# A change to a kernel

A Trainium2 kernel in raw Bass for eight cores. Each change is traced through the code before it is run; then its result is given, and at the end why.

## The inputs

From the reference program:

~~~python
kernel_name = 'mk_prb_d2_jaxref_1024_1f14f0'
~~~

The reference program's inputs, by name, type and shape, before any split over the cores:

~~~text
L0_attn_x: float32 [16, 2048, 1024]
L0_attn_Wq: float32 [1024, 1024]
L0_attn_Wk: float32 [1024, 1024]
L0_attn_Wv: float32 [1024, 1024]
L0_attn_Wg: float32 [1024, 1024]
L0_attn_bg: float32 [1024]
L0_attn_Wo: float32 [1024, 1024]
L0_ffn_W1: float32 [4096, 1024]
L0_ffn_b1: float32 [4096]
L0_ffn_W2: float32 [1024, 4096]
L0_ffn_b2: float32 [1024]
L1_attn_Wq: float32 [1024, 1024]
L1_attn_Wk: float32 [1024, 1024]
L1_attn_Wv: float32 [1024, 1024]
L1_attn_Wo: float32 [1024, 1024]
L1_attn_xsa_scale: float32 [1]
L1_ffn_W1: float32 [4096, 1024]
L1_ffn_b1: float32 [4096]
L1_ffn_W2: float32 [1024, 4096]
L1_ffn_b2: float32 [1024]
~~~

## The kernel

This version passes the check below. Parts that the changes do not touch are left out, as marked.

~~~python
import os
from contextlib import ExitStack
import numpy as np
import ml_dtypes
import concourse.bass as bass
import concourse.mybir as mybir
from concourse.bass_utils import run_bass_kernel_spmd
F32 = mybir.dt.float32
BF16 = mybir.dt.bfloat16
F8 = mybir.dt.float8e4
AF = mybir.ActivationFunctionType
ALU = mybir.AluOpType
AX = mybir.AxisListType
H = 16
HD = 64
D = 1024
FF = 4096
P = 128
NB = 16
NBB = 8
NF = 8
NT = 32
LN_EPS = 1e-5
XSA_EPS = 1e-8
RND = 12582912.0
W_SHAPES = {
# ... lines 27 to 35 left out
LAID = {"L0_ffn_W1": "rows", "L1_ffn_W1": "rows", "L0_ffn_W2": "cols", "L1_ffn_W2": "cols",
        "L1_attn_Wk": "rows", "L1_attn_Wv": "rows", "L1_attn_Wq": "rows", "L1_attn_Wo": "rows"}
ATTN1 = ("L1_attn_Wk", "L1_attn_Wv", "L1_attn_Wq", "L1_attn_Wo")
def _consts():
    bf = ml_dtypes.bfloat16
    blk = np.zeros((P, P), dtype=np.float32)
    blk[:64, :64] = 1.0
    blk[64:, 64:] = 1.0
    return {
        "c_ident": np.eye(P, dtype=np.float32).astype(bf),
        "c_mask": np.triu(np.ones((P, P), dtype=np.float32)).astype(bf),
        "c_blk": blk.astype(bf),
        "c_ones": np.ones((P, P), dtype=np.float32),
        "c_onesb": np.ones((P, 64), dtype=np.float32).astype(bf),
    }
class Eng:
    def __init__(self, e):
        self.e = e
        self.met = {}
    def wait_ge(self, sem, val):
        if val <= 0 or self.met.get(sem.name, 0) >= val:
            return
        self.met[sem.name] = val
        self.e.wait_ge(sem, val)
class Turns:
    def __init__(self):
        self.at = {}
        self.used = 0
    def fill(self, key):
        self.at[key] = len(self.at)
        return self.at[key]
    def take(self, key):
        n = self.at[key]
        assert n == self.used, (key, n, self.used)
        self.used += 1
        return n
class Sems:
    pass
class Ctx:
    pass
def lay_out(k, w):
    if LAID.get(k) == "rows":
        n = w.shape[0] // P
        w = w.reshape(n, P, 8, P).transpose(0, 3, 2, 1).reshape(n, P, D)
    elif LAID.get(k) == "cols":
        w = w.T.reshape(w.shape[1] // P, P, D)
    return np.ascontiguousarray(w)
def dev_shape(k, s):
    return [max(s) // P, P, D] if k in LAID else s
def kernel(**inputs):
    x = np.ascontiguousarray(np.asarray(inputs["L0_attn_x"], dtype=np.float32))
    B, S, Dm = x.shape
    n_cores = 8
    b_loc = B // n_cores
    consts = _consts()
    nc = build_program()
    laid = {k: lay_out(k, np.asarray(inputs[k], dtype=np.float32)) for k in W_SHAPES}
    in_maps = []
    for c in range(n_cores):
        m = {"x_in": x[c * b_loc:(c + 1) * b_loc]}
        for k in W_SHAPES:
            m[k] = laid[k]
        m.update(consts)
        in_maps.append(m)
    res = run_bass_kernel_spmd(nc, in_maps, core_ids=list(range(n_cores)))
    return np.concatenate([r["x_out"] for r in res.results], axis=0)
def build_program():
    nc = bass.Bass("TRN2", target_bir_lowering=False)
    with ExitStack() as stack:
        emit_all(nc, stack)
    return nc
def emit_all(nc, stack):
    K = Ctx()
    S = Sems()
    K.S = S
    K.stack = stack
    K.nc = nc
    K.pe, K.ve, K.se = Eng(nc.tensor), Eng(nc.vector), Eng(nc.scalar)
    K.sp, K.gp = Eng(nc.sync), Eng(nc.gpsimd)
    K.T0, K.T1 = Turns(), Turns()
    K.x_in = nc.dram_tensor("x_in", [2, 2048, D], F32, kind="ExternalInput")
    K.x_out = nc.dram_tensor("x_out", [2, 2048, D], F32, kind="ExternalOutput")
    K.W = {k: nc.dram_tensor(k, dev_shape(k, s), F32, kind="ExternalInput")
           for k, s in W_SHAPES.items()}
    cd = {}
    for k, s, t in (("c_ident", P, BF16), ("c_mask", P, BF16),
                    ("c_blk", P, BF16), ("c_ones", P, F32), ("c_onesb", 64, BF16)):
        cd[k] = nc.dram_tensor(k, [P, s], t, kind="ExternalInput")
    K.s_xn0 = nc.dram_tensor("s_xn0", [NT, P, D], BF16)
    K.s_of = nc.dram_tensor("s_of", [NT, P, D], BF16)
    K.s_xn1 = nc.dram_tensor("s_xn1", [NT, P, D], BF16)
    K.s_q1 = nc.dram_tensor("s_q1", [NT, P, D], BF16)
    K.s_x1 = nc.dram_tensor("s_x1", [NT, P, D], F32)
    K.s_x2 = nc.dram_tensor("s_x2", [NT, P, D], F32)
    K.s_w1t = [nc.dram_tensor(f"s_w1t{i}", [32, P, D], F8) for i in (0, 1)]
    K.s_w2t = [nc.dram_tensor(f"s_w2t{i}", [32, P, D], F8) for i in (0, 1)]
    K.s_wT = {k: nc.dram_tensor("s_" + k + "T", [8, P, D], BF16) for k in ATTN1}
    K.ps = stack.enter_context(nc.psum_tensor("ps", [P, 4096], F32))
    def sb(name, shape, dt):
        return stack.enter_context(nc.sbuf_tensor(name, shape, dt))
    def sem(name):
        return stack.enter_context(nc.semaphore(name))
    K.ident = sb("ident", [P, P], BF16)
    K.mask = sb("mask", [P, P], BF16)
    K.blk = sb("blk", [P, P], BF16)
    K.ones = sb("ones", [P, P], F32)
    K.onesb = sb("onesb", [P, 64], BF16)
    K.epsc = sb("epsc", [P, 1], F32)
    K.nbg = sb("nbg", [P, 8], F32)
    K.b1c0 = sb("b1c0", [P, 32], F32)
    K.sums = sb("sums", [P, 64], F32)
    K.psum2 = sb("psum2", [P, 2], F32)
    K.ws = [sb(f"ws{i}", [P, 2], F32) for i in (0, 1)]
    K.th = sb("th", [P, 2], F32)
    K.thn = sb("thn", [P, 2], F32)
    K.s1all = sb("s1all", [P, NT], F32)
    S.c_ld = sem("c_ld")
    S.ph = sem("ph")
    S.t0, S.t0e = sem("t0_full"), sem("t0_free")
    S.t1, S.t1e = sem("t1_full"), sem("t1_free")
    S.wl = [sem(f"wn_ld{i}") for i in range(3)]
    S.stg = [sem(f"stage_st{i}") for i in range(2)]
    S.p_abs = sem("prep_abs")
    S.p_sum = sem("prep_sum")
    S.p_tern = sem("prep_tern")
    K.phase = 0
    K.wl_val = {}
    K.wl_cnt = [0, 0, 0]
    K.stg_base = [0, 0]
    with nc.allow_non_contiguous_dma(reason="one-time small bias loads"):
        sp = nc.sync
        sp.dma_start(K.ident[:], cd["c_ident"].ap()).then_inc(S.c_ld, 16)
        sp.dma_start(K.mask[:], cd["c_mask"].ap()).then_inc(S.c_ld, 16)
        sp.dma_start(K.blk[:], cd["c_blk"].ap()).then_inc(S.c_ld, 16)
        sp.dma_start(K.ones[:], cd["c_ones"].ap()).then_inc(S.c_ld, 16)
        sp.dma_start(K.onesb[:], cd["c_onesb"].ap()).then_inc(S.c_ld, 16)
        sp.dma_start(K.nbg[:], K.W["L0_attn_bg"].ap().rearrange(
            "(i p) -> p i", p=P)).then_inc(S.c_ld, 16)
        sp.dma_start(K.b1c0[:], K.W["L0_ffn_b1"].ap().rearrange(
            "(i p) -> p i", p=P)).then_inc(S.c_ld, 16)
    K.n_c = 7 * 16
    S.c_rdy = sem("c_rdy")
    K.ve.wait_ge(S.c_ld, K.n_c)
    nc.vector.memset(K.epsc[:], LN_EPS)
    nc.vector.drain()
    nc.vector.tensor_scalar_mul(K.nbg[:], K.nbg[:], -1.0)
    nc.vector.drain().then_inc(S.c_rdy, 1)
    for q in (K.pe, K.se):
        q.wait_ge(S.c_rdy, 1)
    phase1(K)
    end_phase(K)
    phase2(K)
    end_phase(K)
    for bi in (0, 1):
        phase3(K, bi)
        end_phase(K)
    phase4(K)
def end_phase(K):
    K.phase += 1
    S = K.S
    K.nc.tensor.drain().then_inc(S.ph, 1)
    K.nc.vector.drain().then_inc(S.ph, 1)
    K.nc.scalar.drain().then_inc(S.ph, 1)
    K.nc.gpsimd.drain().then_inc(S.ph, 1)
    K.nc.sync.drain().then_inc(S.ph, 1)
    for q in (K.pe, K.ve, K.se, K.sp, K.gp):
        q.wait_ge(S.ph, 5 * K.phase)
def bank(K, b, n=1):
    return K.ps[:, b * 512:(b + n) * 512]
def t16(K, b, dt):
    return K.ps[:, b * 512:(b + 1) * 512].bitcast(dt)
def spread_row(K, dst, row, n, b0, loaded, done):
    K.pe.wait_ge(loaded, 16)
    for i in range(n // 512):
        mm = K.nc.tensor.matmul(bank(K, b0 + i), K.ones[0:1, :], row[:, i * 512:(i + 1) * 512],
                                start=True, stop=True)
    mm.then_inc(done, 1)
    K.ve.wait_ge(done, 1)
    K.nc.vector.tensor_copy(dst, bank(K, b0, n // 512))
def by_tile(ap, t):
    return ap.rearrange("p (t j c) -> p t j c", t=t, j=8)
def prep_buffers(K, sk, tag, nw):
    nc = K.nc
    K.nw = nw
    K.wn = [sk.enter_context(nc.sbuf_tensor(f"wn{tag}{i}", [P, D], F32)) for i in range(nw)]
    K.below = [sk.enter_context(nc.sbuf_tensor(f"below{tag}{i}", [P, D], BF16)) for i in (0, 1)]
    K.tern = [sk.enter_context(nc.sbuf_tensor(f"tern{tag}{i}", [P, D], F8)) for i in (0, 1)]
def prep_load_wn(K, L, n):
    gp, S = K.gp, K.S
    s = n % K.nw
    m = n - K.nw
    if m >= 64:
        gp.wait_ge(S.p_tern, 64 * L + m - 63)
    elif m >= 0:
        gp.wait_ge(S.p_abs, 64 * L + m + 1)
    w = K.W[f"L{L}_ffn_W1" if n % 64 < 32 else f"L{L}_ffn_W2"]
    K.nc.gpsimd.dma_start(K.wn[s][:], w.ap()[n % 32]).then_inc(S.wl[s], 16)
    K.wl_val[(L, n)] = (s, K.wl_cnt[s] + 16)
    K.wl_cnt[s] += 16
def prep_abs(K, L, n):
    s, v = K.wl_val[(L, n)]
    K.se.wait_ge(K.S.wl[s], v)
    K.nc.scalar.activation(K.wn[s][:], K.wn[s][:], AF.Abs,
                           accum_out=K.sums[:, n:n + 1]).then_inc(K.S.p_abs, 1)
def prep_scale_pe(K, L):
    n = K.T0.fill(("scale", L))
    K.pe.wait_ge(K.S.t0e, n)
    K.pe.wait_ge(K.S.p_sum, L + 1)
    K.nc.tensor.matmul(K.ps[:, 6 * 512:6 * 512 + 2], K.ones[:], K.psum2[:],
                       start=True, stop=True).then_inc(K.S.t0, 1)
def prep_scale_ve(K, L):
    ve, S, v = K.ve, K.S, K.nc.vector
    ve.wait_ge(S.p_abs, 64 * (L + 1))
    v.reduce_sum(K.psum2[:, 0:1], K.sums[:, 0:32], axis=AX.X)
    v.reduce_sum(K.psum2[:, 1:2], K.sums[:, 32:64], axis=AX.X)
    v.drain().then_inc(S.p_sum, 1)
    n = K.T0.take(("scale", L))
    ve.wait_ge(S.t0, n + 1)
    v.tensor_scalar(K.ws[L][:], K.ps[:, 6 * 512:6 * 512 + 2], 1.0 / (FF * D),
                    1e-8 if L == 0 else 1e-5, ALU.mult, ALU.max).then_inc(S.t0e, 1)
    v.drain()
    v.tensor_scalar_mul(K.th[:], K.ws[L][:], 0.5)
    v.tensor_scalar_mul(K.thn[:], K.ws[L][:], -0.5)
    v.drain()
def prep_tern(K, L, m):
    ve, S, v = K.ve, K.S, K.nc.vector
    s, val = K.wl_val[(L, 64 + m)]
    c = 0 if m < 32 else 1
    ve.wait_ge(S.wl[s], val)
    v.tensor_scalar(K.below[m % 2][:], K.wn[s][:], K.thn[:, c:c + 1], None, ALU.is_lt)
    v.drain()
    ve.wait_ge(S.stg[m % 2], K.stg_base[m % 2] + 16 * (m // 2))
    v.scalar_tensor_tensor(K.tern[m % 2][:], K.wn[s][:], K.th[:, c:c + 1], K.below[m % 2][:],
                           ALU.is_gt, ALU.subtract, saturate=False).then_inc(S.p_tern, 1)
def prep_store(K, L, m):
    gp, S = K.gp, K.S
    gp.wait_ge(S.p_tern, 64 * L + m + 1)
    dst = K.s_w1t[L].ap()[m] if m < 32 else K.s_w2t[L].ap()[m - 32]
    K.nc.gpsimd.dma_start(dst, K.tern[m % 2][:]).then_inc(S.stg[m % 2], 16)
PREP1 = (0, 2, 4, 6, 8, 11, 12, 15)
def phase1(K):
    S, nc = K.S, K.nc
    with ExitStack() as sk:
        def sb(name, shape, dt):
            return sk.enter_context(nc.sbuf_tensor(name, shape, dt))
        def sem(name):
            return K.stack.enter_context(nc.semaphore(name))
        K.wproj = [sb("w" + c, [P, 8 * D], BF16) for c in "gvkq"]
        K.xt = [sb(f"xt{i}", [P, 2 * D], F32) for i in (0, 1)]
        K.xtok = [sb(f"xtok{i}", [P, D], BF16) for i in (0, 1)]
        K.xnb = [sb(f"xnb{i}", [P, 2 * D], BF16) for i in (0, 1)]
        K.kfm = [sb(f"kfm{i}", [P, 2 * D], BF16) for i in (0, 1)]
        K.qfm = [sb(f"qfm{i}", [P, 2 * D], BF16) for i in (0, 1)]
        K.vtok = [sb(f"vtok{i}", [P, 2 * D], BF16) for i in (0, 1)]
        K.ktok = [sb(f"ktok{i}", [P, 2 * D], BF16) for i in (0, 1)]
        K.G2 = [sb(f"G2{i}", [P, 2 * D], BF16) for i in (0, 1)]
        K.F = sb("F", [P, 2 * D], BF16)
        K.vtfm = sb("vtfm", [P, 2 * D], BF16)
        K.spg = [sb(f"spg{i}", [P, 512], F32) for i in (0, 1)]
        K.cs = [sb(f"cs{i}", [P, 513], F32) for i in (0, 1)]
        K.sm = [sb(f"sm{i}", [P, 4], F32) for i in (0, 1)]
        K.Tb = [sb(f"Tb{i}", [P, 16], F32) for i in (0, 1)]
        K.ees = sb("ees", [P, 16], F32)
        K.EE = [sb(f"EE{i}", [P, 16], F32) for i in (0, 1)]
        K.At = [sb(f"At{i}", [P, D], BF16) for i in (0, 1)]
        K.Wst = sb("Wst", [P, D], BF16)
        K.WT = sb("WT", [P, D], BF16)
        K.of = [sb(f"of{i}", [P, D], BF16) for i in (0, 1)]
        K.bn = sb("bn", [P, 24], F32)
        K.mv = sb("mv", [P, 4], F32)
        K.rl = sb("rl", [P, 2], F32)
        K.rstd = sb("rstd", [P, 2], F32)
        K.nb = sb("nb", [P, 2], F32)
        prep_buffers(K, sk, "a", 3)
        S.x_ld = [sem(f"x_ld{i}") for i in (0, 1)]
        S.xn_st = [sem(f"xn_st{i}") for i in (0, 1)]
        S.of_st = [sem(f"of_st{i}") for i in (0, 1)]
        S.wp_ld = [sem(f"wp_ld{i}") for i in range(4)]
        S.p_grp, S.a_h, S.v_h = sem("proj_done"), sem("proj_act"), sem("proj_ve")
        S.a_sp, S.v_cc, S.a_f = sem("softplus"), sem("gate_cc"), sem("gate_f")
        S.v_ee, S.a_ee = sem("ee_sum"), sem("ee_exp")
        S.v_st, S.a_rs, S.v_nb, S.a_xn = (sem("ln_stats"), sem("ln_rstd"),
                                          sem("ln_nb"), sem("ln_xn"))
        S.p_s, S.v_s = sem("score_done"), sem("score_mask")
        S.p_o, S.v_o = sem("out_done"), sem("out_gate")
        S.p_p, S.v_w = sem("state_done"), sem("state_decay")
        K.pcnt = {}
        n = 0
        for b in range(NB):
            for c in range(2):
                K.pcnt[(b, c)] = n
                if not (b % NBB == NBB - 1 and c == 1):
                    n += 2
        K.pcnt[(NB, 0)] = n
# ... lines 330 to 334 left out
        K.stg_base = [512, 512]
def p1_first(b, c):
    return b % NBB == 0 and c == 0
def p1_last(b, c):
    return b % NBB == NBB - 1 and c == 1
def p1_bank_free(K, n):
    if n < 0:
        return
    b, g = divmod(n, 16)
    if 4 <= g < 8:
        K.pe.wait_ge(K.S.v_h, 4 * b + g - 3)
    else:
        K.pe.wait_ge(K.S.a_h, 12 * b + (g + 1 if g < 4 else g - 3))
def p1_pe(K):
    pe, S, t = K.pe, K.S, K.nc.tensor
# ... lines 350 to 395 left out
def p1_pe_chunk(K, b, c, r):
    pe, S, t = K.pe, K.S, K.nc.tensor
# ... lines 398 to 412 left out
    if r in (2, 4):
# ... lines 414 to 418 left out
        first = p1_first(b, c)
        if not first:
            pe.wait_ge(S.t0e, K.T0.at[("wt", b, 0) if c else ("wt", b - 1, 1)] + 1)
        at = K.At[oh % 2]
        for jj in range(4):
            j = 4 * h + jj
            outs = [bank(K, 4)[par * 64:par * 64 + 64, jj * P:(jj + 1) * P] for par in (0, 1)]
            for par in (0, 1):
                hc = c * D + j * P + par * 64
                mm = t.matmul(outs[par], K.vtok[b % 2][:, hc:hc + 64],
                              at[:, par * 512 + jj * P:par * 512 + (jj + 1) * P],
                              start=True, stop=first, skip_group_check=True)
            if not first:
                for par in (0, 1):
                    hc = j * P + par * 64
# ... lines 434 to 436 left out
        mm.then_inc(S.p_o, 1)
    if r in (4, 5) and not p1_last(b, c):
        h = r - 4
        pc = K.pcnt[(b, c)] + h
# ... lines 441 to 443 left out
        for jj in range(4):
            j = 4 * h + jj
            o = bank(K, 5)[:, jj * P:(jj + 1) * P]
            if not first:
                t.matmul(o, K.ident[:], K.Wst[:, j * P:(j + 1) * P], start=True, stop=False)
            mm = t.matmul(o, K.vtok[b % 2][:, c * D + j * P:c * D + (j + 1) * P],
                          K.ktok[b % 2][:, c * D + j * P:c * D + (j + 1) * P],
                          start=first, stop=True)
        mm.then_inc(S.p_p, 1)
    if r == 6 and not p1_last(b, c):
        k = K.T0.fill(("wt", b, c))
        pe.wait_ge(S.t0e, k)
# ... lines 456 to 461 left out
    S, g = K.S, K.nc.gpsimd
# ... lines 463 to 473 left out
def p1_se(K):
    se, S, a = K.se, K.S, K.nc.scalar
    for it in range(-1, NB + 1):
        for g in range(16):
# ... lines 478 to 540 left out
            if 0 <= it < 8 and g % 2 == 0:
                prep_abs(K, 0, 8 * it + g // 2)
def p1_ve(K):
    ve, S, v = K.ve, K.S, K.nc.vector
# ... lines 545 to 548 left out
    for it in range(-1, NB + 1):
        lb = it + 1
        for g in range(16):
# ... lines 552 to 584 left out
            if it == 8 and g == 0:
                prep_scale_ve(K, 0)
                prep_tern(K, 0, 0)
            if 8 <= it < NB and g in PREP1:
                m = 8 * (it - 8) + PREP1.index(g) + 1
                if m < 64:
                    prep_tern(K, 0, m)
def p1_ve_gate(K, it, g):
    ve, S, v = K.ve, K.S, K.nc.vector
# ... lines 594 to 596 left out
    v.drain()
    v.tensor_tensor(sm[:], cs[:, 0:385:128], cs[:, 128:513:128], ALU.add)
    v.tensor_tensor(T[:, 4 * g:4 * g + 4], cs[:, 128:513:128], cs[:, 0:385:128], ALU.subtract)
    v.drain()
    v.scalar_tensor_tensor(
        sp.ap().rearrange("p (q t) -> p q t", q=4),
        sm.ap().unsqueeze(2).broadcast_to([P, 4, P]), -0.5,
        cs[:, 1:513].rearrange("p (q t) -> p q t", q=4),
        ALU.mult, ALU.add).then_inc(S.v_cc, 1)
    if g == 3:
        ve.wait_ge(S.a_ee, it)
        Tp = K.Tb[(it + 1) % 2]
        v.tensor_tensor(K.ees[:, 0:8], T[:, 0:16:2], T[:, 1:16:2], ALU.add)
        v.tensor_tensor(K.ees[:, 8:16], Tp[:, 1:16:2], T[:, 0:16:2], ALU.add)
        v.drain().then_inc(S.v_ee, 1)
def p1_ve_chunk(K, b, c, r):
    ve, S, v = K.ve, K.S, K.nc.vector
    ck = 2 * b + c
    if r in (0, 2):
        sh = 2 * ck + r // 2
        ve.wait_ge(S.p_s, sh + 1)
        ve.wait_ge(S.p_o, sh - 1)
        v.tensor_tensor(K.At[sh % 2].ap().rearrange("p (h t) -> p h t", h=8),
                        bank(K, 2, 2).rearrange("p (h t) -> p h t", h=8),
                        K.mask.ap().unsqueeze(1).broadcast_to([P, 8, P]),
                        ALU.mult).then_inc(S.v_s, 1)
    if r in (2, 4):
        h = (r - 2) // 2
        oh = 2 * ck + h
        ve.wait_ge(S.p_o, oh + 1)
        ve.wait_ge(S.a_f, 8 * (b + 1))
        ve.wait_ge(S.of_st[ck % 2], 16 * (ck // 2))
        g2 = K.G2[b % 2].ap().rearrange("p (j t) -> p j t", j=8)
        v.tensor_tensor(K.of[ck % 2][:, h * 512:(h + 1) * 512].rearrange("p (j t) -> p j t", j=4),
                        bank(K, 4).rearrange("p (j t) -> p j t", j=4),
                        g2[:, 4 * h:4 * h + 4, c * P:(c + 1) * P],
                        ALU.mult).then_inc(S.v_o, 1)
    if r in (4, 5) and not p1_last(b, c):
        h = r - 4
        ve.wait_ge(S.p_p, K.pcnt[(b, c)] + h + 1)
        ve.wait_ge(S.a_ee, b + 1 + c)
        ee = K.EE[(b + c) % 2]
        v.tensor_tensor(K.Wst[:, h * 512:(h + 1) * 512].rearrange("p (j t) -> p j t", j=4),
                        bank(K, 5).rearrange("p (j t) -> p j t", j=4),
                        ee[:, 8 * c + 4 * h:8 * c + 4 * h + 4].unsqueeze(2).broadcast_to([P, 4, P]),
                        ALU.mult).then_inc(S.v_w, 1)
    if r == 6 and not p1_last(b, c):
        k = K.T0.take(("wt", b, c))
        ve.wait_ge(S.t0, k + 1)
        v.tensor_tensor(K.WT.ap().rearrange("p (j t) -> p j t", j=8),
                        t16(K, 6, BF16).rearrange("p (j t) -> p j t", j=8),
                        K.blk.ap().unsqueeze(1).broadcast_to([P, 8, P]),
                        ALU.mult).then_inc(S.t0e, 1)
def p1_sp(K):
    sp, S, s = K.sp, K.S, K.nc.sync
    x = K.x_in.ap().rearrange("b (n t p) d -> (b n) p t d", t=2, p=P)
    for it in range(-1, NB + 1):
        lb = it + 2
        if it == -1:
            s.dma_start(K.xt[0].ap().rearrange("p (t d) -> p t d", t=2), x[0]).then_inc(S.x_ld[0], 16)
        if lb < NB:
            if lb >= 2:
                sp.wait_ge(S.a_xn, 2 * (lb - 1))
            s.dma_start(K.xt[lb % 2].ap().rearrange("p (t d) -> p t d", t=2),
                        x[lb]).then_inc(S.x_ld[lb % 2], 16)
        if it >= 1:
            p1_sp_of(K, 2 * (it - 1))
        if it + 1 < NB:
            n = it + 1
            sp.wait_ge(S.t0e, K.T0.at[("x", n, 1)] + 1)
            s.dma_start(K.s_xn0.ap()[2 * n:2 * n + 2].rearrange("t p c -> p t c"),
                        K.xnb[n % 2].ap().rearrange("p (t c) -> p t c", t=2)).then_inc(S.xn_st[n % 2], 16)
        if it >= 1:
            p1_sp_of(K, 2 * (it - 1) + 1)
    for i in (0, 1):
        sp.wait_ge(S.of_st[i], 16 * NB)
        sp.wait_ge(S.xn_st[i], 16 * NB // 2)
def p1_sp_of(K, ck):
    K.sp.wait_ge(K.S.v_o, 2 * ck + 2)
    K.nc.sync.dma_start(K.s_of.ap()[ck], K.of[ck % 2][:]).then_inc(K.S.of_st[ck % 2], 16)
def phase2(K):
    S, nc = K.S, K.nc
    with ExitStack() as sk:
        def sb(name, shape, dt):
            return sk.enter_context(nc.sbuf_tensor(name, shape, dt))
        def sem(name):
            return K.stack.enter_context(nc.semaphore(name))
        K.w1f = sb("w1f", [P, 32 * D], F8)
        K.w2f = sb("w2f", [P, 32 * D], F8)
        K.wo = sb("wo", [P, 8 * D], BF16)
        K.xnB = [sb(f"xnB{i}", [P, 4 * D], BF16) for i in (0, 1)]
        K.ofB = sb("ofB", [P, 4 * D], BF16)
        K.hT = sb("hT", [P, 32 * 512], BF16)
        K.xr = [sb(f"xr{i}", [P, D], F32) for i in range(4)]
        K.xc = sb("xc", [P, D], F32)
        K.qh = sb("qh", [P, D], BF16)
        K.xn1 = sb("xn1", [P, D], BF16)
        K.qst = [sb(f"qst{i}", [P, D], BF16) for i in (0, 1)]
        K.xst = [sb(f"xst{i}", [P, D], BF16) for i in (0, 1)]
        K.b2bc = sb("b2bc", [P, D], F32)
        K.b2row = sb("b2row", [1, D], F32)
        K.bn2 = sb("bn2", [P, 48], F32)
        K.mv2 = sb("mv2", [P, 8], F32)
        K.std = sb("std", [P, 4], F32)
        K.rs2 = sb("rs2", [P, 4], F32)
        K.qm = sb("qm", [P, 4], F32)
        prep_buffers(K, sk, "b", 2)
        S.w2_ld = [sem(f"w2_ld{i}") for i in range(8)]
        S.wo_ld = sem("wo_ld")
        S.b2_ld = sem("b2_ld")
        S.w1_ld = [sem(f"w1_ld{i}") for i in range(8)]
        S.wT_cv = sem("wT_cast")
        S.xb_ld = [sem(f"xb_ld{i}") for i in (0, 1)]
        S.of_ld = sem("of_ld")
        S.xr_ld = [sem(f"xr_ld{i}") for i in range(4)]
        S.x1_st = [sem(f"x1_st{i}") for i in range(4)]
        S.q_st = [sem(f"q_st{i}") for i in (0, 1)]
        S.xs_st = [sem(f"xs_st{i}") for i in (0, 1)]
        S.p_f1, S.a_g = sem("ff1_done"), sem("gelu_done")
        S.p_f2, S.v_acc = sem("ff2_done"), sem("resid_done")
        S.p_b2, S.v_b2 = sem("bias_spread"), sem("bias_copied")
        S.v_mv, S.a_sd = sem("ln1_stats"), sem("ln1_std")
        S.v_xc, S.v_q, S.a_x1 = sem("ln1_centred"), sem("ln1_q"), sem("ln1_xn")
        spread_row(K, K.b2bc[:], K.b2row, D, 2, S.b2_ld, S.p_b2)
        nc.vector.drain().then_inc(S.v_b2, 1)
        K.pe.wait_ge(S.v_b2, 1)
        p2_pe(K)
        p2_gp(K)
        p2_se(K)
        p2_ve(K)
        p2_sp(K)
def p2_tern_at(n, ft):
    if 4 <= n < 8 and ft % 2 == 1:
        return 16 * (n - 4) + ft // 2
    return None
def p2_pe(K):
    pe, S, t = K.pe, K.S, K.nc.tensor
    for n in range(NF + 1):
        for ft in range(32):
            h = 32 * n + ft
            if n < NF:
                pe.wait_ge(S.w1_ld[ft // 4], 16)
                pe.wait_ge(S.xb_ld[n % 2], 16 * (n // 2 + 1))
                pe.wait_ge(S.a_g, h - 1)
                xb = by_tile(K.xnB[n % 2], 4)
                o = bank(K, h % 2).rearrange("p (a b) -> p a b", a=4)
                for j in range(8):
                    mm = t.matmul(o, K.w1f[:, ft * D + j * P:ft * D + (j + 1) * P], xb[:, :, j, :],
                                  start=j == 0, stop=j == 7)
                mm.then_inc(S.p_f1, 1)
            if n >= 1 and ft >= 6 and ft % 6 < 2 and ft < 26:
                tl = 4 * (n - 1) + ft // 6 - 1
                if ft % 6 == 0:
                    k = K.T0.fill(("q", tl))
                    pe.wait_ge(S.t0e, k)
                    pe.wait_ge(S.v_q, tl + 1)
                    ps = t16(K, 6, BF16)
                    for j in range(8):
                        mm = t.transpose(ps[:, j * P:(j + 1) * P],
                                         K.qh[:, j * P:(j + 1) * P], K.ident[:])
                    mm.then_inc(S.t0, 1)
                else:
                    k = K.T1.fill(("x1", tl))
                    pe.wait_ge(S.t1e, k)
                    pe.wait_ge(S.a_x1, tl + 1)
                    ps = t16(K, 7, BF16)
                    for j in range(8):
                        mm = t.transpose(ps[:, j * P:(j + 1) * P],
                                         K.xn1[:, j * P:(j + 1) * P], K.ident[:])
                    mm.then_inc(S.t1, 1)
            if n == 4 and ft == 0:
                prep_scale_pe(K, 1)
        if n == NF:
            break
        for tt in range(4):
            u = 4 * n + tt
            b0 = 2 + 2 * (u % 2)
            pe.wait_ge(S.v_acc, u - 1)
            pe.wait_ge(S.of_ld, 16 * (n + 1))
            pe.wait_ge(S.wo_ld, 16)
            for j in range(8):
                for hf in (0, 1):
                    t.matmul(bank(K, b0 + hf), K.ofB[:, tt * D + j * P:tt * D + (j + 1) * P],
                             K.wo[:, j * D + hf * 512:j * D + (hf + 1) * 512],
                             start=j == 0, stop=False)
            for ft in range(32):
                pe.wait_ge(S.a_g, 32 * n + ft + 1)
                pe.wait_ge(S.w2_ld[ft // 4], 16)
                for hf in (0, 1):
                    mm = t.matmul(bank(K, b0 + hf),
                                  K.hT[:, ft * 512 + tt * P:ft * 512 + (tt + 1) * P],
                                  K.w2f[:, ft * D + hf * 512:ft * D + (hf + 1) * 512],
                                  start=False, stop=ft == 31)
            mm.then_inc(S.p_f2, 1)
def p2_gp(K):
    S, gp, g = K.S, K.gp, K.nc.gpsimd
    g.dma_start(K.wo.ap().rearrange("p (j e) -> p j e", j=8),
                K.W["L0_attn_Wo"].ap().rearrange("(j p) e -> p j e", p=P)).then_inc(S.wo_ld, 16)
    for i in range(64):
        prep_load_wn(K, 1, i)
        if i % 2 == 0:
            k = i // 2
            g.dma_start(K.s_wT[ATTN1[k // 8]].ap()[k % 8],
                        K.W[ATTN1[k // 8]].ap()[k % 8]).then_inc(S.wT_cv, 16)
    for i in range(64):
        prep_load_wn(K, 1, 64 + i)
        if i >= 3:
            prep_store(K, 1, i - 3)
    for m in (61, 62, 63):
        prep_store(K, 1, m)
    for i in (0, 1):
        gp.wait_ge(S.stg[i], K.stg_base[i] + 16 * 32)
    gp.wait_ge(S.wT_cv, 16 * 32)
def p2_se(K):
    se, S, a = K.se, K.S, K.nc.scalar
    for n in range(NF + 1):
        for ft in range(32):
            h = 32 * n + ft
            if n < NF:
                se.wait_ge(S.p_f1, h + 1)
                se.wait_ge(S.p_f2, 4 * n)
                a.activation(K.hT[:, ft * 512:(ft + 1) * 512], bank(K, h % 2), AF.Gelu,
                             bias=K.b1c0[:, ft:ft + 1]).then_inc(S.a_g, 1)
            if n >= 1 and ft == 2:
                se.wait_ge(S.v_mv, n)
                a.activation(K.std[:], K.mv2.ap().rearrange("p (t s) -> p t s", t=4)[:, :, 1],
                             AF.Sqrt, bias=K.epsc[:]).then_inc(S.a_sd, 1)
            if n >= 1 and ft >= 5 and ft < 26:
                tl = 4 * (n - 1) + (ft + 1) // 6 - 1
                if ft % 6 == 5:
                    se.wait_ge(S.v_xc, tl + 1)
                    if tl >= 1:
                        se.wait_ge(S.t1, K.T1.at[("x1", tl - 1)] + 1)
                    a.activation(K.xn1[:], K.xc[:], AF.Identity,
                                 scale=K.rs2[:, tl % 4:tl % 4 + 1]).then_inc(S.a_x1, 1)
                if ft % 6 == 1:
                    k = K.T1.take(("x1", tl))
                    se.wait_ge(S.t1, k + 1)
                    se.wait_ge(S.xs_st[tl % 2], 16 * (tl // 2))
                    a.activation(K.xst[tl % 2][:], t16(K, 7, BF16), AF.Copy).then_inc(S.t1e, 1)
            if n < 4 and ft % 2 == 0:
                prep_abs(K, 1, 16 * n + ft // 2)
def p2_ve(K):
    ve, S, v = K.ve, K.S, K.nc.vector
    mv = K.mv2.ap().rearrange("p (t s) -> p t s", t=4)
    for n in range(NF + 1):
        for ft in range(32):
            if n >= 1 and ft == 3:
                ve.wait_ge(S.a_sd, n)
                v.reciprocal(K.rs2[:], K.std[:])
                v.drain()
            if n >= 1 and ft % 6 == 4 and ft < 24:
                tl = 4 * (n - 1) + ft // 6
                i = tl % 4
                rs = K.rs2[:, i:i + 1]
                ve.wait_ge(S.a_x1, tl)
                v.tensor_scalar(K.xc[:], K.xr[i][:], mv[:, i, 0:1], None,
                                ALU.subtract).then_inc(S.v_xc, 1)
                v.drain()
                v.tensor_reduce(K.qm[:, 0:1], K.xc[:], axis=AX.X, op=ALU.max,
                                apply_absolute_value=True)
                v.drain()
                v.tensor_scalar(K.qm[:, 1:2], K.qm[:, 0:1], rs, 1e-5, ALU.mult, ALU.max)
                v.drain()
                v.reciprocal(K.qm[:, 2:3], K.qm[:, 1:2])
                v.tensor_scalar_mul(K.s1all[:, tl:tl + 1], K.qm[:, 1:2], 1.0 / 127.0)
                v.drain()
                v.tensor_scalar(K.qm[:, 3:4], K.qm[:, 2:3], rs, 127.0, ALU.mult, ALU.mult)
                v.drain()
                if tl >= 1:
                    ve.wait_ge(S.t0, K.T0.at[("q", tl - 1)] + 1)
                ve.wait_ge(S.x1_st[i], 16 * n)
                v.tensor_scalar(K.xr[i][:], K.xc[:], K.qm[:, 3:4], RND, ALU.mult, ALU.add)
                v.drain()
                v.tensor_scalar(K.qh[:], K.xr[i][:], RND, None,
                                ALU.subtract).then_inc(S.v_q, 1)
            if n >= 1 and ft >= 6 and ft % 6 == 0 and ft < 26:
                tl = 4 * (n - 1) + ft // 6 - 1
                k = K.T0.take(("q", tl))
                ve.wait_ge(S.t0, k + 1)
                ve.wait_ge(S.q_st[tl % 2], 16 * (tl // 2))
                v.tensor_copy(K.qst[tl % 2][:], t16(K, 6, BF16)).then_inc(S.t0e, 1)
            if n < NF and ft >= 28:
                tt = ft - 28
                ve.wait_ge(S.xr_ld[tt], 16 * (n + 1))
                v.tensor_tensor(K.xr[tt][:], K.xr[tt][:], K.b2bc[:], ALU.add)
            if n == 4 and ft == 0:
                prep_scale_ve(K, 1)
                prep_tern(K, 1, 0)
            m = p2_tern_at(n, ft)
            if m is not None and m < 63:
                prep_tern(K, 1, m + 1)
        if n == NF:
            break
        for tt in range(4):
            u = 4 * n + tt
            ve.wait_ge(S.p_f2, u + 1)
            v.drain()
            v.tensor_tensor(K.xr[tt][:], K.xr[tt][:], bank(K, 2 + 2 * (u % 2), 2),
                            ALU.add).then_inc(S.v_acc, 1)
            v.drain()
            for q in (0, 1):
                v.bn_stats(K.bn2[:, tt * 12 + q * 6:tt * 12 + (q + 1) * 6],
                           K.xr[tt][:, q * 512:(q + 1) * 512])
            v.drain()
            v.bn_aggr(mv[:, tt, :], K.bn2[:, tt * 12:(tt + 1) * 12])
        v.drain().then_inc(S.v_mv, 1)
def p2_sp(K):
    sp, S, s = K.sp, K.S, K.nc.sync
    x = K.x_in.ap().rearrange("b (t p) d -> (b t) p d", p=P)
    def load_w(dst, src, q, done):
        s.dma_start(dst[:, q * 4 * D:(q + 1) * 4 * D].rearrange("p (t c) -> p t c", t=4),
                    src.ap()[4 * q:4 * q + 4].rearrange("t p c -> p t c")).then_inc(done[q], 16)
    def load_xb(n):
        sp.wait_ge(S.p_f1, 32 * (n - 1))
        s.dma_start(K.xnB[n % 2].ap().rearrange("p (t c) -> p t c", t=4),
                    K.s_xn0.ap()[4 * n:4 * n + 4].rearrange("t p c -> p t c")).then_inc(S.xb_ld[n % 2], 16)
    s.dma_start(K.b2row[:], K.W["L0_ffn_b2"].ap().rearrange("(o f) -> o f", o=1)).then_inc(S.b2_ld, 16)
    load_xb(0)
    for q in range(8):
        load_w(K.w1f, K.s_w1t[0], q, S.w1_ld)
    for n in range(NF + 1):
        for ft in range(32):
            h = 32 * n + ft
            if n == 0 and ft % 4 == 0:
                load_w(K.w2f, K.s_w2t[0], ft // 4, S.w2_ld)
            if n < NF and ft == 2:
                sp.wait_ge(S.p_f2, 4 * n)
                s.dma_start(K.ofB.ap().rearrange("p (t c) -> p t c", t=4),
                            K.s_of.ap()[4 * n:4 * n + 4].rearrange("t p c -> p t c")).then_inc(S.of_ld, 16)
            if n + 1 < NF and ft == 20:
                load_xb(n + 1)
            if n < NF and ft in (6, 12, 18, 24):
                tt = ft // 6 - 1
                sp.wait_ge(S.v_q, 4 * (n - 1) + tt + 1)
                sp.wait_ge(S.x1_st[tt], 16 * n)
                s.dma_start(K.xr[tt][:], x[4 * n + tt]).then_inc(S.xr_ld[tt], 16)
            if n >= 1 and ft >= 7 and ft < 27 and ft % 6 in (1, 2):
                tl = 4 * (n - 1) + ft // 6 - 1
                if ft % 6 == 1:
                    sp.wait_ge(S.t0e, K.T0.at[("q", tl)] + 1)
                    s.dma_start(K.s_q1.ap()[tl], K.qst[tl % 2][:]).then_inc(S.q_st[tl % 2], 16)
                else:
                    sp.wait_ge(S.t1e, K.T1.at[("x1", tl)] + 1)
                    s.dma_start(K.s_xn1.ap()[tl], K.xst[tl % 2][:]).then_inc(S.xs_st[tl % 2], 16)
        if n == NF:
            break
        for tt in range(4):
            u = 4 * n + tt
            sp.wait_ge(S.v_acc, u + 1)
            s.dma_start(K.s_x1.ap()[u], K.xr[tt][:]).then_inc(S.x1_st[tt], 16)
    for i in range(4):
        sp.wait_ge(S.x1_st[i], 16 * NF)
    for i in (0, 1):
        sp.wait_ge(S.q_st[i], 16 * NT // 2)
        sp.wait_ge(S.xs_st[i], 16 * NT // 2)
QC = 4
LAG = 2
NP = 8
def phase3(K, bi):
    S, nc = K.S, K.nc
    with ExitStack() as sk:
        def sb(name, shape, dt, st=sk):
            return st.enter_context(nc.sbuf_tensor(f"{name}{bi}", shape, dt))
        def sem(name):
            return K.stack.enter_context(nc.semaphore(name))
        K.kT = sb("kT", [P, 8 * 2048], BF16)
        K.vk = sb("vk", [P, 16 * D], BF16)
        K.uT = sb("uT", [P, 8 * 2048], BF16)
        K.wqT = sb("wqT", [P, 8 * D], BF16)
        K.woT = sb("woT", [P, 8 * D], BF16)
        K.qT = sb("qT", [P, 8 * 512], BF16)
        K.xk = [sb(f"xk{i}_", [P, 4 * D], BF16) for i in (0, 1)]
        K.Oc = sb("Oc", [P, 512], F32)
        K.Dc = sb("Dc", [P, 512], F32)
        K.prod = sb("prod", [P, 512], BF16)
        K.tq = sb("tq", [P, 512], F32)
        K.Rc = sb("Rc", [P, 512], F32)
        K.ssq = sb("ssq", [P, 32], F32)
        K.lsq = sb("lsq", [P, 32], F32)
        K.rsv = sb("rsv", [P, 32], F32)
        K.nxs = sb("nxs", [P, 1], F32)
        K.xsr = sb("xsr", [1, 1], F32)
        K.shc = sb("shc", [P, 1], F32)
        K.xeps = sb("xeps", [P, 1], F32)
        with ExitStack() as ska:
            K.wkT = sb("wkT", [P, 8 * D], BF16, ska)
            K.wvT = sb("wvT", [P, 8 * D], BF16, ska)
            K.vsq = sb("vsq", [P, D], F32, ska)
            K.utok = [sb(f"utok{i}_", [P, D], BF16, ska) for i in (0, 1)]
        with ExitStack() as skb:
            K.Pr = [sb(f"Pr{i}_", [P, D], BF16, skb) for i in range(NP)]
            K.at = [sb(f"at{i}_", [P, 8 * 512], BF16, skb) for i in (0, 1)]
            K.xh = [sb(f"xh{i}_", [P, 512], F32, skb) for i in (0, 1)]
        if bi == 0:
            S.wk_ld, S.wv_ld, S.wq_ld, S.wo1_ld = (sem("wk_ld"), sem("wv_ld"),
                                                   sem("wq_ld"), sem("wo1_ld"))
            S.nx_ld, S.p_nx, S.v_nx = sem("nx_ld"), sem("nx_spread"), sem("nx_ready")
            S.xk_ld = [sem(f"xk_ld{i}") for i in (0, 1)]
            S.p_h3, S.a_h3, S.v_h3 = sem("kvq_done"), sem("kvq_act"), sem("kvq_ve")
            S.v_ssq, S.a_rsv, S.v_ut = sem("v_ssq"), sem("v_rsqrt"), sem("u_tok")
            S.p_qk, S.a_ex, S.p_av = sem("qk_done"), sem("exp_done"), sem("av_done")
            S.v_od, S.v_pr, S.p_dot, S.v_t = (sem("o_copied"), sem("o_prod"),
                                              sem("dot_done"), sem("dot_used"))
            S.p_q3, S.v_q3 = sem("q_done"), sem("q_ve")
            S.v_at = sem("attn_done")
            S.p_wo, S.v_wo = sem("wo_done"), sem("wo_added")
            S.xh_ld = [sem(f"xh_ld{i}") for i in (0, 1)]
            S.x2_st = [sem(f"x2_st{i}") for i in (0, 1)]
        p3_pe(K, bi)
        p3_se(K, bi)
        p3_ve(K, bi)
        p3_sp(K, bi)
def p3_group_free(K, bi, n):
    if n < 0:
        return
    if n >= 64:
        K.pe.wait_ge(K.S.a_h3, 40 * bi + n - 64 + 33)
    elif n % 4 < 2:
        K.pe.wait_ge(K.S.a_h3, 40 * bi + 2 * (n // 4) + n % 4 + 1)
    else:
        K.pe.wait_ge(K.S.v_h3, 32 * bi + 2 * (n // 4) + n % 4 - 1)
def p3_pe(K, bi):
    pe, S, t = K.pe, K.S, K.nc.tensor
    wv = K.wvT.ap().rearrange("p (i j r) -> p i j r", i=8, j=8)
    pe.wait_ge(S.nx_ld, 16 * (bi + 1))
    t.matmul(bank(K, 7)[:, 0:1], K.ones[0:1, :], K.xsr[:], start=True,
             stop=True).then_inc(S.p_nx, 1)
    for n in range(72):
        b, s, g = n // 16, n % 16 // 4, n % 4
        ld = min(b, 4)
        p3_group_free(K, bi, n - 2)
        pe.wait_ge(S.xk_ld[ld % 2], 64 * bi + 16 * (ld // 2 + 1))
        xb = by_tile(K.xk[ld % 2], 4)
        o = bank(K, n % 2)
        if n < 64 and g >= 2:
            pe.wait_ge(S.wv_ld, 16 * (bi + 1))
            for j in range(8):
                mm = t.matmul(o.rearrange("p (a b) -> p a b", a=4), xb[:, s, j, :],
                              wv[:, 4 * (g - 2):4 * (g - 2) + 4, j, :],
                              start=j == 0, stop=j == 7)
        else:
            if n < 64:
                e, w = 2 * s + g, K.wkT
                pe.wait_ge(S.wk_ld, 16 * (bi + 1))
            else:
# ... lines 1043 to 1063 left out
    base = 512 * bi
# ... lines 1065 to 1101 left out
    pe, S, t = K.pe, K.S, K.nc.tensor
# ... lines 1103 to 1121 left out
def p3_pe_dot(K, bi, m):
    pe, S = K.pe, K.S
    pe.wait_ge(S.v_pr, 32 * bi + m + 1)
    n = max(0, m - 8)
    if m == 31:
        n = 23
    pe.wait_ge(S.v_wo, 32 * bi + n)
    K.nc.tensor.matmul(bank(K, 7), K.blk[:], K.prod[:], start=True,
                       stop=True).then_inc(S.p_dot, 1)
def p3_pe_wo(K, bi, u, js):
    pe, S, t = K.pe, K.S, K.nc.tensor
    qc, tt, hf = u // 8, u % 8 // 2, u % 2
    pe.wait_ge(S.wo1_ld, 16 * (bi + 1))
    pe.wait_ge(S.v_at, 32 * bi + 8 * (qc + 1))
# ... lines 1136 to 1139 left out
    for j in js:
        mm = t.matmul(bank(K, 7).rearrange("p (a b) -> p a b", a=4),
                      K.at[qc % 2][:, j * 512 + tt * P:j * 512 + (tt + 1) * P],
                      w[:, 4 * hf:4 * hf + 4, j, :], start=j == 0, stop=j == 7)
        if j == 7:
            mm.then_inc(S.p_wo, 1)
def p3_se(K, bi):
    se, S, a = K.se, K.S, K.nc.scalar
# ... lines 1148 to 1161 left out
    base = 512 * bi
# ... lines 1163 to 1168 left out
def p3_se_norm(K, bi, tl):
    se, S, a = K.se, K.S, K.nc.scalar
    c = slice(16 * (tl % 2), 16 * (tl % 2) + 16)
    se.wait_ge(S.v_ssq, 16 * bi + tl + 1)
    a.activation(K.lsq[:, c], K.ssq[:, c], AF.Ln, bias=K.xeps[:])
    a.drain()
    a.activation(K.rsv[:, c], K.lsq[:, c], AF.Exp, scale=-0.5).then_inc(S.a_rsv, 1)
def p3_ve(K, bi):
    ve, S, v = K.ve, K.S, K.nc.vector
# ... lines 1178 to 1182 left out
    for tl in range(18):
# ... lines 1184 to 1221 left out
def p3_ve_unit(K, bi, q):
    ve, S, v = K.ve, K.S, K.nc.vector
    k = K.T0.take(("u", bi, q))
    ve.wait_ge(S.t0, k + 1)
    v.tensor_copy(K.uT.ap().rearrange("p (j t) -> p j t", j=8)[:, :, q * P:(q + 1) * P],
                  t16(K, 6, BF16).rearrange("p (j t) -> p j t", j=8)).then_inc(S.t0e, 1)
def p3_ve_pair(K, bi, m):
    ve, S, v = K.ve, K.S, K.nc.vector
# ... lines 1230 to 1248 left out
def p3_ve_wo(K, bi, u):
    ve, S, v = K.ve, K.S, K.nc.vector
    ve.wait_ge(S.p_wo, 32 * bi + u + 1)
    ve.wait_ge(S.xh_ld[u % 2], 16 * (16 * bi + u // 2 + 1))
    v.tensor_tensor(K.xh[u % 2][:], K.xh[u % 2][:], bank(K, 7), ALU.add).then_inc(S.v_wo, 1)
def p3_sp(K, bi):
    sp, S, s = K.sp, K.S, K.nc.sync
    def load_x(ld):
        b = ld % 4
        if ld >= 2:
            n = 16 * (ld - 1) if ld < 6 else 72
            sp.wait_ge(S.p_h3, 72 * bi + n)
        if ld >= 7:
            sp.wait_ge(S.p_q3, 24 * bi + 8 * (ld - 6))
        s.dma_start(K.xk[ld % 2].ap().rearrange("p (t c) -> p t c", t=4),
                    K.s_xn1.ap()[16 * bi + 4 * b:16 * bi + 4 * b + 4].rearrange("t p c -> p t c")
                    ).then_inc(S.xk_ld[ld % 2], 16)
    def load_w(dst, key, done):
        s.dma_start(dst.ap().rearrange("p (i c) -> p i c", i=8),
                    K.s_wT[key].ap().rearrange("i p c -> p i c")).then_inc(done, 16)
# ... lines 1269 to 1289 left out
def p3_sp_half(K, bi, u, out):
    sp, S, s = K.sp, K.S, K.nc.sync
    tl, hf = 16 * bi + u // 2, u % 2
    cols = slice(hf * 512, (hf + 1) * 512)
    if out:
        sp.wait_ge(S.v_wo, 32 * bi + u + 1)
        s.dma_start(K.s_x2.ap()[tl][:, cols], K.xh[u % 2][:]).then_inc(S.x2_st[u % 2], 16)
    else:
        sp.wait_ge(S.x2_st[u % 2], 16 * (16 * bi + u // 2))
        s.dma_start(K.xh[u % 2][:], K.s_x1.ap()[tl][:, cols]).then_inc(S.xh_ld[u % 2], 16)
def phase4(K):
    S, nc = K.S, K.nc
    with ExitStack() as sk:
        def sb(name, shape, dt):
            return sk.enter_context(nc.sbuf_tensor(name, shape, dt))
        def sem(name):
            return K.stack.enter_context(nc.semaphore(name))
        K.u1 = sb("u1", [P, 32 * D], F8)
        K.u2 = sb("u2", [P, 32 * D], F8)
        K.q1 = [sb(f"q1{i}", [P, D], BF16) for i in range(3)]
        K.x2 = [sb(f"x2{i}", [P, D], F32) for i in range(3)]
        K.h4 = [sb(f"h4{i}", [P, FF], BF16) for i in (0, 1)]
        K.q2 = sb("q2", [P, FF], BF16)
        K.z = [sb(f"z{i}", [P, 512], F32) for i in (0, 1)]
        K.b1bc = sb("b1bc", [P, FF], F32)
        K.b2b1 = sb("b2b1", [P, D], F32)
        K.s1w = sb("s1w", [P, NT], F32)
        K.mx = sb("mx", [P, 8], F32)
        K.sc4 = sb("sc4", [P, 4], F32)
        K.s2 = [sb(f"s2{i}", [P, 1], F32) for i in (0, 1)]
        K.hq = [sb(f"hq{i}", [P, D], F32) for i in (0, 1)]
        S.b4_ld, S.b5_ld = sem("b4_ld"), sem("b5_ld")
        S.p_b4, S.p_b5 = sem("b2_spread"), sem("b1_spread")
        S.q1_ld = [sem(f"q1_ld{i}") for i in range(3)]
        S.x2_ld = [sem(f"x2_ld{i}") for i in range(3)]
        S.xo_st = [sem(f"xo_st{i}") for i in range(3)]
        S.p_g4, S.v_z, S.a_g4 = sem("f1_done"), sem("f1_scaled"), sem("f1_gelu")
        S.v_q4 = sem("h_quant")
        S.p_o4, S.v_o4 = sem("f2_done"), sem("f2_out")
        S.v_b4, S.v_b5 = sem("b2_copied"), sem("b1_copied")
# ... lines 1330 to 1340 left out
    pe, S, t = K.pe, K.S, K.nc.tensor
# ... lines 1342 to 1385 left out
    se, S, a = K.se, K.S, K.nc.scalar
# ... lines 1387 to 1402 left out
def p4_ve(K):
    ve, S, v = K.ve, K.S, K.nc.vector
    v.tensor_scalar(K.s1w[:], K.s1all[:], K.ws[1][:, 0:1], None, ALU.mult)
    v.drain()
    for it in range(NT + 1):
# ... lines 1408 to 1425 left out
        if it < NT:
# ... lines 1427 to 1433 left out
            v.reciprocal(sc[:, 2:3], sc[:, 1:2])
            v.tensor_scalar(K.s2[it % 2][:], sc[:, 1:2], K.ws[1][:, 1:2], None, ALU.mult)
            v.drain()
            h = K.h4[it % 2]
            for q in range(4):
                cols = slice(q * D, (q + 1) * D)
                v.tensor_scalar(K.hq[q % 2][:], h[:, cols], sc[:, 2:3], RND, ALU.mult, ALU.add)
                v.drain()
                v.tensor_scalar(h[:, cols], K.hq[q % 2][:], RND, None,
                                ALU.subtract).then_inc(S.v_q4, 1)
        if it >= 1:
# ... lines 1445 to 1449 left out
def p4_ve_max(K, it, fc):
    K.ve.wait_ge(K.S.a_g4, 8 * it + fc + 1)
    K.nc.vector.tensor_reduce(K.mx[:, fc:fc + 1], K.h4[it % 2][:, fc * 512:(fc + 1) * 512],
                              axis=AX.X, op=ALU.max, apply_absolute_value=True)
def p4_sp(K):
    sp, S, s = K.sp, K.S, K.nc.sync
    xo = K.x_out.ap().rearrange("b (t p) d -> (b t) p d", p=P)
    def load_u(dst, src, q, done):
        s.dma_start(dst[:, q * 4 * D:(q + 1) * 4 * D].rearrange("p (t c) -> p t c", t=4),
                    src.ap()[4 * q:4 * q + 4].rearrange("t p c -> p t c")).then_inc(done[q], 16)
    def load_t(it):
        sp.wait_ge(S.p_g4, 8 * (it - 2))
        s.dma_start(K.q1[it % 3][:], K.s_q1.ap()[it]).then_inc(S.q1_ld[it % 3], 16)
        sp.wait_ge(S.xo_st[it % 3], 16 * (it // 3))
        s.dma_start(K.x2[it % 3][:], K.s_x2.ap()[it]).then_inc(S.x2_ld[it % 3], 16)
# ... lines 1465 to 1484 left out
~~~

## The check

Each version is built for the chip and then run in the instruction-level simulator with its race detector on. The run must end, and the outputs must be finite and agree with the reference within bounds. A version can fail by a data race, a semaphore race, a deadlock, NaN or inf, wrong values, a read of memory that it has not written, or a refusal by the build. The simulator fills memory that was never written with NaN and refuses most reads of bytes that still belong to an earlier tile.

## Change 1, to the kernel above

~~~diff
--- before.py
+++ after.py
@@ -153,14 +153,14 @@
     S.ph = sem("ph")
     S.t0, S.t0e = sem("t0_full"), sem("t0_free")
     S.t1, S.t1e = sem("t1_full"), sem("t1_free")
-    S.wl = [sem(f"wn_ld{i}") for i in range(3)]
+    S.wl = [sem(f"wn_ld{i}") for i in range(6)]
     S.stg = [sem(f"stage_st{i}") for i in range(2)]
     S.p_abs = sem("prep_abs")
     S.p_sum = sem("prep_sum")
     S.p_tern = sem("prep_tern")
     K.phase = 0
     K.wl_val = {}
-    K.wl_cnt = [0, 0, 0]
+    K.wl_cnt = [0] * 6
     K.stg_base = [0, 0]
     with nc.allow_non_contiguous_dma(reason="one-time small bias loads"):
         sp = nc.sync
@@ -700,7 +700,7 @@
         K.std = sb("std", [P, 4], F32)
         K.rs2 = sb("rs2", [P, 4], F32)
         K.qm = sb("qm", [P, 4], F32)
-        prep_buffers(K, sk, "b", 2)
+        prep_buffers(K, sk, "b", 6)
         S.w2_ld = [sem(f"w2_ld{i}") for i in range(8)]
         S.wo_ld = sem("wo_ld")
         S.b2_ld = sem("b2_ld")
@@ -725,10 +725,6 @@
         p2_se(K)
         p2_ve(K)
         p2_sp(K)
-def p2_tern_at(n, ft):
-    if 4 <= n < 8 and ft % 2 == 1:
-        return 16 * (n - 4) + ft // 2
-    return None
 def p2_pe(K):
     pe, S, t = K.pe, K.S, K.nc.tensor
     for n in range(NF + 1):
@@ -744,9 +740,9 @@
                     mm = t.matmul(o, K.w1f[:, ft * D + j * P:ft * D + (j + 1) * P], xb[:, :, j, :],
                                   start=j == 0, stop=j == 7)
                 mm.then_inc(S.p_f1, 1)
-            if n >= 1 and ft >= 6 and ft % 6 < 2 and ft < 26:
-                tl = 4 * (n - 1) + ft // 6 - 1
-                if ft % 6 == 0:
+            if n >= 1 and ft >= 8 and ft % 6 in (2, 3) and ft < 28:
+                tl = 4 * (n - 1) + (ft - 8) // 6
+                if ft % 6 == 2:
                     k = K.T0.fill(("q", tl))
                     pe.wait_ge(S.t0e, k)
                     pe.wait_ge(S.v_q, tl + 1)
@@ -821,21 +817,23 @@
                 se.wait_ge(S.v_mv, n)
                 a.activation(K.std[:], K.mv2.ap().rearrange("p (t s) -> p t s", t=4)[:, :, 1],
                              AF.Sqrt, bias=K.epsc[:]).then_inc(S.a_sd, 1)
-            if n >= 1 and ft >= 5 and ft < 26:
-                tl = 4 * (n - 1) + (ft + 1) // 6 - 1
-                if ft % 6 == 5:
+            if n >= 1 and ft >= 5 and ft < 29:
+                if ft % 6 == 5 and ft < 24:
+                    tl = 4 * (n - 1) + ft // 6
                     se.wait_ge(S.v_xc, tl + 1)
                     if tl >= 1:
                         se.wait_ge(S.t1, K.T1.at[("x1", tl - 1)] + 1)
                     a.activation(K.xn1[:], K.xc[:], AF.Identity,
                                  scale=K.rs2[:, tl % 4:tl % 4 + 1]).then_inc(S.a_x1, 1)
-                if ft % 6 == 1:
+                if ft % 6 == 4 and ft >= 10:
+                    tl = 4 * (n - 1) + (ft - 10) // 6
                     k = K.T1.take(("x1", tl))
                     se.wait_ge(S.t1, k + 1)
                     se.wait_ge(S.xs_st[tl % 2], 16 * (tl // 2))
                     a.activation(K.xst[tl % 2][:], t16(K, 7, BF16), AF.Copy).then_inc(S.t1e, 1)
-            if n < 4 and ft % 2 == 0:
-                prep_abs(K, 1, 16 * n + ft // 2)
+        if n < 4:
+            for i in range(16):
+                prep_abs(K, 1, 16 * n + i)
 def p2_ve(K):
     ve, S, v = K.ve, K.S, K.nc.vector
     mv = K.mv2.ap().rearrange("p (t s) -> p t s", t=4)
@@ -870,8 +868,8 @@
                 v.drain()
                 v.tensor_scalar(K.qh[:], K.xr[i][:], RND, None,
                                 ALU.subtract).then_inc(S.v_q, 1)
-            if n >= 1 and ft >= 6 and ft % 6 == 0 and ft < 26:
-                tl = 4 * (n - 1) + ft // 6 - 1
+            if n >= 1 and ft >= 9 and ft % 6 == 3 and ft < 28:
+                tl = 4 * (n - 1) + (ft - 9) // 6
                 k = K.T0.take(("q", tl))
                 ve.wait_ge(S.t0, k + 1)
                 ve.wait_ge(S.q_st[tl % 2], 16 * (tl // 2))
@@ -882,10 +880,6 @@
                 v.tensor_tensor(K.xr[tt][:], K.xr[tt][:], K.b2bc[:], ALU.add)
             if n == 4 and ft == 0:
                 prep_scale_ve(K, 1)
-                prep_tern(K, 1, 0)
-            m = p2_tern_at(n, ft)
-            if m is not None and m < 63:
-                prep_tern(K, 1, m + 1)
         if n == NF:
             break
         for tt in range(4):
@@ -900,6 +894,9 @@
                            K.xr[tt][:, q * 512:(q + 1) * 512])
             v.drain()
             v.bn_aggr(mv[:, tt, :], K.bn2[:, tt * 12:(tt + 1) * 12])
+            if n >= 4 and tt < 3:
+                for i in range(4 if tt else 8):
+                    prep_tern(K, 1, 16 * (n - 4) + (4 * tt + 4 if tt else 0) + i)
         v.drain().then_inc(S.v_mv, 1)
 def p2_sp(K):
     sp, S, s = K.sp, K.S, K.nc.sync
@@ -931,9 +928,9 @@
                 sp.wait_ge(S.v_q, 4 * (n - 1) + tt + 1)
                 sp.wait_ge(S.x1_st[tt], 16 * n)
                 s.dma_start(K.xr[tt][:], x[4 * n + tt]).then_inc(S.xr_ld[tt], 16)
-            if n >= 1 and ft >= 7 and ft < 27 and ft % 6 in (1, 2):
-                tl = 4 * (n - 1) + ft // 6 - 1
-                if ft % 6 == 1:
+            if n >= 1 and ft >= 10 and ft < 30 and ft % 6 in (4, 5):
+                tl = 4 * (n - 1) + (ft - 10) // 6
+                if ft % 6 == 4:
                     sp.wait_ge(S.t0e, K.T0.at[("q", tl)] + 1)
                     s.dma_start(K.s_q1.ap()[tl], K.qst[tl % 2][:]).then_inc(S.q_st[tl % 2], 16)
                 else:
~~~

### Trace

1. The diff, hunk by hunk.
 - `S.wl` grows from 3 to 6 semaphores and `K.wl_cnt` becomes six zeros.
 - `prep_buffers(K, sk, "b", 6)`: phase 2 has six `wnb` tiles of [P, 1024] F32 where it had two.
 - `p2_tern_at` is deleted.
 - `p2_pe`: the transposes of `qh` (bank 6) and `xn1` (bank 7) move from ft 6, 7, 12, 13... to ft 8, 9, 14, 15, 20, 21, 26, 27.
 - `p2_se`: the `xst` copies move to ft 10, 16, 22, 28; the `prep_abs` calls move behind the ft loop, 16 per n for n < 4.
 - `p2_ve`: the `qst` copies move to ft 9, 15, 21, 27; `prep_tern` moves into the tt loop for n >= 4.
 - `p2_sp`: the stores of `qst` and `xst` move to ft 10, 11, ..., 28, 29.

2. Do the six slots line up with the load semaphores? `s = n % K.nw`, `m = n - K.nw`. Loads 0 to 5 do not wait; load 6 waits `p_abs` >= 64 + 0 + 1 = 65, the abs of load 0, which last used slot 0. Load 64 has m = 58 and waits `p_abs` >= 123, the abs of load 58, slot 4 for both (64 % 6 = 58 % 6 = 4). Load 70 has m = 64 and waits `p_tern` >= 64 + 64 - 63 = 65, tern 0 of this layer, which read load 64. Load 127 has m = 121 and waits 122, tern 57, load 121. Each slot has one load in flight, and phase 1's counts carry on in `K.wl_cnt[s]`. Slot reuse is ordered by the `then_inc(S.p_tern, 1)` of the second reader, the first being drained before it.

3. Can the gpsimd queue and the vector queue block each other? At turn i, gpsimd issues load 64+i after tern i-6, then store i-3 after tern i-3. Tern m waits `S.stg[m % 2]` for store m-2, issued at turn m+1; the load ahead of it waits only for tern m-5. At m = 2, store 0 follows load 67, which has m = 61 and needs only `p_abs`. At the end stores 61, 62, 63 follow the loop, and tern 63 needs store 61, which needs tern 61. No cycle there.

4. Are all ternary tiles made once and in order? For n = 4: tt 0 gives m 0..7, tt 1 gives base 8 and m 8..11, tt 2 gives base 12 and m 12..15. For n = 7, 48..63. That is 64 tiles in ascending order. `prep_scale_ve(K, 1)` stays at n = 4, ft = 0, ahead of all of them, and ends in a drain after `th` and `thn`. `below[m % 2]` is rewritten two tiles later, with the drain of tile m+1 between.

5. Does the batch of `prep_abs` starve the scale? Scalar runs 16 after each of n = 0..3, so `p_abs` reaches 128 after n = 3. The vector wait for 128 at n = 4, ft = 0 needs loads that depend on `p_abs` alone. The PE scale matmul sits after its ft = 0 group of n = 4 and waits `p_sum` >= 2, whose drain needs no PE work of n = 4. It closes.

6. Do the turns on banks 6 and 7 match? PE fills q tiles at ft 8, 14, 20, 26 with tl offset (ft - 8) // 6 = 0, 1, 2, 3, and x1 tiles at 9, 15, 21, 27 with the same offsets. Vector takes q at 9, 15, 21, 27; scalar takes x1 at 10, 16, 22, 28, and `ft < 29` admits 28. The scale turn falls after the q turns of n = 3 on both sides, so the assert in `take` holds.
   For n = 1: vector produces `qh` 0 at ft 4, PE transposes at 8, vector copies at 9, SP stores at 10; `qh` 1 at ft 10 waits `K.T0.at[("q", 0)] + 1`. Scalar's `xn1` 1 at ft 11 waits T1 of tile 0, filled at PE ft 9. At n = 8 the same ft loop runs, giving tiles 28..31. SP's reload of `xr` at ft 6, 12, 18, 24 still waits `v_q`. No wait was lost with the move.

7. Does `bn_aggr` lose an ordering, with terns now behind it? The terns touch `below`, `tern`, `wn`; `mv` is read only after `v.drain().then_inc(S.v_mv, 1)`, which remains.

8. Does phase 2 still fit in SBUF? The growth is 4 × 4096 = 16384 bytes per partition, so the sum is taken in bytes.
 - `w1f`, `w2f`, `hT`: 3 × 32768 = 98304.
 - `wo` 16384, `xnB` 2 × 8192 = 16384, `xr` 4 × 4096 = 16384: 147456.
 - `ofB` 8192: 155648. `xc` 4096: 159744.
 - `qh`, `xn1` 2 × 2048: 163840. `qst`, `xst` 4 × 2048: 172032.
 - `b2bc` 4096 and `b2row` 4096 (a [1, D] tile reserves its bytes on all partitions): 180224.
 - `bn2` 192, `mv2` 32, `std`, `rs2`, `qm` 16 each: 180496.
 - `wnb` 6 × 4096 = 24576: 205072. `belowb` 2 × 2048: 209168. `ternb` 2 × 1024: 211216.

9. The tensors of `emit_all` stay live: `ident`, `mask`, `blk` 768; `ones` 512; `onesb` 128; `epsc` 4; `nbg` 32; `b1c0` 128; `sums` 256; `psum2` 8; `ws` 16; `th`, `thn` 16; `s1all` 128. That is 1996. The total is 213212 bytes, before any padding.

10. Against what limit? The Trainium skill, on the SBUF page, gives 224 KiB active per partition on trn2, less a 16 KiB descriptor scratch, about 208 KiB usable. 208 × 1024 = 212992. The total exceeds it by 220 bytes; rounding small tiles up would only widen this. Is there a passing phase that shows a larger limit? Phase 3's largest moment, with `ska` open, is 165264 + 40960 + 1996 = 208220, below 212992. Phase 1's printed tensors come to 182768 + 1996. Phase 2 before the change was 196828. None contradicts the limit.

11. Could scoping spare the 220 bytes? All phase 2 tensors enter the one `sk` stack and nothing is released before `prep_buffers(K, sk, "b", 6)`, so all coexist. The last `tern` tile, at 211216 + 1996, is the one that has no room.

12. Weighing: semaphores, turns and waits close by the lines above. The space sum does not, and an allocation refusal comes while the program is built, ahead of any run. The margin is small and the page says "about", so some doubt remains, but the forecast is that the build refuses the kernel for lack of SBUF.

Verdict before the run: the build refuses it (chance of passing: 12 in 100).

### Result

The version was refused by the build.

~~~text
AssertionError: ran out of SBUF while allocating tensor ternb1 (dt.float8e4[128, 1024]); need 1024B, have 448B (base=228896, top=229344)
  line 105, in build_program: emit_all(nc, stack)
  line 187, in emit_all: phase2(K)
  line 703, in phase2: prep_buffers(K, sk, "b", 6)
  line 222, in prep_buffers: K.tern = [sk.enter_context(nc.sbuf_tensor(f"tern{tag}{i}", [P, D], F8)) for i in (0, 1)]
~~~

## Trying a fix

Steps 8 to 11 found this. ternb1 needs 1024B with 448B left, 576 short; step 10's 220 left out padding. `b2row` reserves 4096 bytes for one early row. Placing it in `xc`, unused until n = 1, frees them and keeps six slots.

~~~diff
--- before.py
+++ after.py
@@ -695,5 +695,5 @@
         K.xst = [sb(f"xst{i}", [P, D], BF16) for i in (0, 1)]
         K.b2bc = sb("b2bc", [P, D], F32)
-        K.b2row = sb("b2row", [1, D], F32)
+        K.b2row = K.xc[0:1, :]
         K.bn2 = sb("bn2", [P, 48], F32)
         K.mv2 = sb("mv2", [P, 8], F32)
~~~

Removing 4096 bytes covers the 576 missing and leaves 3520 after `ternb1`. The new risk is the shared row: the load precedes the matmuls through `b2_ld`, and the vector queue waits `p_b2` before its first write of `xc`, so no overlap is unordered. The slice is used only by `[:]` and column slices. The six slots, moved turns and terns closed in steps 2 to 7, but a hidden fault remains possible. Chance of passing: 88 in 100.

The patched version passed the check.

The run confirms that six slots fit once `b2row` lies in `xc`, and that the moved turns, copies and ternary tiles pass with them; nothing was run on a chip. The patch cures the fault for the check and keeps all of the change. It gives up only the row's separate storage. The printed lines bear out that the slice is used only by `[:]` and column slices in phase 2; lines of the other phases are left out, and for them the pass is the evidence. "step 10's 220 left out padding" explains at most 324 of the 356 bytes between 220 and 576; `top` lies 32 under 229376.

## Why change 1 failed

A tensor must fit between the allocator's `base` and `top`, and tensors entered in one open stack coexist. The Trainium skill, on the SBUF page, gives 224 KiB active per partition and about 208 KiB usable after the scratch. Before the change `prep_buffers(K, sk, "b", 2)` kept phase 2 16384 bytes smaller, which protected the same allocation line.

On a chip. The build refuses this version, so no program exists and nothing reaches a chip.

The trace in hindsight. The forecast was right. Steps 8 to 10 decided it, and they hold. The 220 bytes came from unpadded sizes and an approximate limit, and step 10 had said that rounding "would only widen this". Step 11 picked the right tensor, the last `tern` tile. The result settles the doubt left in step 12 over the page's "about". The patched version ran with the six slots and the moved work of steps 2 to 7, and its pass agrees with those findings. The verdict rested on no left-out line.

To carry over. When a change adds or enlarges SBUF tensors, add every tensor that is live at the same time in bytes per partition, constants included, against about 208 KiB on trn2. Treat a total within a few hundred bytes of it as at risk, since the build's own count here was higher than the declared sizes.
